# Filler memsets between the embedding gathers on the GpSimd queue

A Trainium2 kernel in raw Bass, reviewed for correctness before it was run.

## The reference

~~~python
import numpy as np
import jax
import jax.numpy as jnp
def _softmax(x, axis=-1):
    return jax.nn.softmax(x, axis=axis)
def _gelu(x):
    return jax.nn.gelu(x, approximate=True)
def _silu(x):
    return jax.nn.silu(x)
def _sigmoid(x):
    return jax.nn.sigmoid(x)
def _layernorm(x, axis=-1, eps=1e-05):
    m = jnp.mean(x, axis=axis, keepdims=True)
    v = jnp.var(x, axis=axis, keepdims=True)
    return (x - m) / jnp.sqrt(v + eps)
def _scatter_add(tgt, idx, src, axis=0):
    return tgt.at[idx].add(src)
def _segment_sum(src, seg, n):
    return jax.ops.segment_sum(src, seg, n)
kernel_name = 'mk_dlrm_tower_d1_rec_r8_8823ed'
def setup_inputs(seed: int=0):
    np.random.seed(seed)
    _w = jnp.asarray
    def _rec_inputs():
        import jax
        import jax.numpy as jnp
        _tk = jax.random.key(seed)
        dense_ctx = jax.random.normal(jax.random.fold_in(_tk, 190), (2048, 16), jnp.float32)
        ids = jnp.stack([jax.random.randint(jax.random.fold_in(_tk, 200 + f), (2048,), 0, v, jnp.int32) for f, v in enumerate([12500, 1000, 1250, 1000, 1000, 12500, 1250, 125000, 125000, 12500, 12500, 1000, 1250, 125000, 1250, 125000, 1250, 125000, 1000, 1250, 1250, 1250, 1250, 1000, 1000, 1250, 12500, 125000, 12500, 125000, 125000, 125000])], axis=1)
        tbl_0 = 0.05 * jax.random.normal(jax.random.fold_in(_tk, 500 + 0), (12500, 16), jnp.float32)
        tbl_1 = 0.05 * jax.random.normal(jax.random.fold_in(_tk, 500 + 1), (1000, 16), jnp.float32)
        tbl_2 = 0.05 * jax.random.normal(jax.random.fold_in(_tk, 500 + 2), (1250, 16), jnp.float32)
        tbl_3 = 0.05 * jax.random.normal(jax.random.fold_in(_tk, 500 + 3), (1000, 16), jnp.float32)
        tbl_4 = 0.05 * jax.random.normal(jax.random.fold_in(_tk, 500 + 4), (1000, 16), jnp.float32)
        tbl_5 = 0.05 * jax.random.normal(jax.random.fold_in(_tk, 500 + 5), (12500, 16), jnp.float32)
        tbl_6 = 0.05 * jax.random.normal(jax.random.fold_in(_tk, 500 + 6), (1250, 16), jnp.float32)
        tbl_7 = 0.05 * jax.random.normal(jax.random.fold_in(_tk, 500 + 7), (125000, 16), jnp.float32)
        tbl_8 = 0.05 * jax.random.normal(jax.random.fold_in(_tk, 500 + 8), (125000, 16), jnp.float32)
        tbl_9 = 0.05 * jax.random.normal(jax.random.fold_in(_tk, 500 + 9), (12500, 16), jnp.float32)
        tbl_10 = 0.05 * jax.random.normal(jax.random.fold_in(_tk, 500 + 10), (12500, 16), jnp.float32)
        tbl_11 = 0.05 * jax.random.normal(jax.random.fold_in(_tk, 500 + 11), (1000, 16), jnp.float32)
        tbl_12 = 0.05 * jax.random.normal(jax.random.fold_in(_tk, 500 + 12), (1250, 16), jnp.float32)
        tbl_13 = 0.05 * jax.random.normal(jax.random.fold_in(_tk, 500 + 13), (125000, 16), jnp.float32)
        tbl_14 = 0.05 * jax.random.normal(jax.random.fold_in(_tk, 500 + 14), (1250, 16), jnp.float32)
        tbl_15 = 0.05 * jax.random.normal(jax.random.fold_in(_tk, 500 + 15), (125000, 16), jnp.float32)
        tbl_16 = 0.05 * jax.random.normal(jax.random.fold_in(_tk, 500 + 16), (1250, 16), jnp.float32)
        tbl_17 = 0.05 * jax.random.normal(jax.random.fold_in(_tk, 500 + 17), (125000, 16), jnp.float32)
        tbl_18 = 0.05 * jax.random.normal(jax.random.fold_in(_tk, 500 + 18), (1000, 16), jnp.float32)
        tbl_19 = 0.05 * jax.random.normal(jax.random.fold_in(_tk, 500 + 19), (1250, 16), jnp.float32)
        tbl_20 = 0.05 * jax.random.normal(jax.random.fold_in(_tk, 500 + 20), (1250, 16), jnp.float32)
        tbl_21 = 0.05 * jax.random.normal(jax.random.fold_in(_tk, 500 + 21), (1250, 16), jnp.float32)
        tbl_22 = 0.05 * jax.random.normal(jax.random.fold_in(_tk, 500 + 22), (1250, 16), jnp.float32)
        tbl_23 = 0.05 * jax.random.normal(jax.random.fold_in(_tk, 500 + 23), (1000, 16), jnp.float32)
        tbl_24 = 0.05 * jax.random.normal(jax.random.fold_in(_tk, 500 + 24), (1000, 16), jnp.float32)
        tbl_25 = 0.05 * jax.random.normal(jax.random.fold_in(_tk, 500 + 25), (1250, 16), jnp.float32)
        tbl_26 = 0.05 * jax.random.normal(jax.random.fold_in(_tk, 500 + 26), (12500, 16), jnp.float32)
        tbl_27 = 0.05 * jax.random.normal(jax.random.fold_in(_tk, 500 + 27), (125000, 16), jnp.float32)
        tbl_28 = 0.05 * jax.random.normal(jax.random.fold_in(_tk, 500 + 28), (12500, 16), jnp.float32)
        tbl_29 = 0.05 * jax.random.normal(jax.random.fold_in(_tk, 500 + 29), (125000, 16), jnp.float32)
        tbl_30 = 0.05 * jax.random.normal(jax.random.fold_in(_tk, 500 + 30), (125000, 16), jnp.float32)
        tbl_31 = 0.05 * jax.random.normal(jax.random.fold_in(_tk, 500 + 31), (125000, 16), jnp.float32)
        _rk = jax.random.fold_in(_tk, 7)
        W_top1 = 0.0441942 * jax.random.normal(jax.random.fold_in(_tk, 801), (512, 512), jnp.float32)
        W_top2 = 0.0441942 * jax.random.normal(jax.random.fold_in(_tk, 802), (512, 256), jnp.float32)
        W_top3 = 0.0625 * jax.random.normal(jax.random.fold_in(_tk, 803), (256, 1), jnp.float32)
        b_top1 = jnp.zeros((512,), jnp.float32)
        b_top2 = jnp.zeros((256,), jnp.float32)
        return (dense_ctx, ids, tbl_0, tbl_1, tbl_2, tbl_3, tbl_4, tbl_5, tbl_6, tbl_7, tbl_8, tbl_9, tbl_10, tbl_11, tbl_12, tbl_13, tbl_14, tbl_15, tbl_16, tbl_17, tbl_18, tbl_19, tbl_20, tbl_21, tbl_22, tbl_23, tbl_24, tbl_25, tbl_26, tbl_27, tbl_28, tbl_29, tbl_30, tbl_31, W_top1, b_top1, W_top2, b_top2, W_top3)
    dense_ctx, ids, tbl_0, tbl_1, tbl_2, tbl_3, tbl_4, tbl_5, tbl_6, tbl_7, tbl_8, tbl_9, tbl_10, tbl_11, tbl_12, tbl_13, tbl_14, tbl_15, tbl_16, tbl_17, tbl_18, tbl_19, tbl_20, tbl_21, tbl_22, tbl_23, tbl_24, tbl_25, tbl_26, tbl_27, tbl_28, tbl_29, tbl_30, tbl_31, W_top1, b_top1, W_top2, b_top2, W_top3 = _rec_inputs()
    def _L0_rec_setup():
        import jax, jax.numpy as jnp
        import numpy as np
        def _pair_indices(num_fields: int):
            row, col = ([], [])
            for i in range(num_fields - 1):
                for j in range(i + 1, num_fields):
                    row.append(i)
                    col.append(j)
            return (np.asarray(row, dtype=np.int32), np.asarray(col, dtype=np.int32))
        key = jax.random.key(seed)
        B, F, D = (2048, 32, 16)
        x = jax.random.normal(key, (B, F, D), dtype=jnp.float32)
        return {'x': x}
    _L0_rec_all = _L0_rec_setup()
    _L0_rec_in = {k: v for k, v in _L0_rec_all.items() if k in ()}
    del _L0_rec_all
    return {'dense_ctx': dense_ctx, 'ids': ids, 'tbl_0': tbl_0, 'tbl_1': tbl_1, 'tbl_2': tbl_2, 'tbl_3': tbl_3, 'tbl_4': tbl_4, 'tbl_5': tbl_5, 'tbl_6': tbl_6, 'tbl_7': tbl_7, 'tbl_8': tbl_8, 'tbl_9': tbl_9, 'tbl_10': tbl_10, 'tbl_11': tbl_11, 'tbl_12': tbl_12, 'tbl_13': tbl_13, 'tbl_14': tbl_14, 'tbl_15': tbl_15, 'tbl_16': tbl_16, 'tbl_17': tbl_17, 'tbl_18': tbl_18, 'tbl_19': tbl_19, 'tbl_20': tbl_20, 'tbl_21': tbl_21, 'tbl_22': tbl_22, 'tbl_23': tbl_23, 'tbl_24': tbl_24, 'tbl_25': tbl_25, 'tbl_26': tbl_26, 'tbl_27': tbl_27, 'tbl_28': tbl_28, 'tbl_29': tbl_29, 'tbl_30': tbl_30, 'tbl_31': tbl_31, 'W_top1': W_top1, 'b_top1': b_top1, 'W_top2': W_top2, 'b_top2': b_top2, 'W_top3': W_top3}
def reference(dense_ctx, ids, tbl_0, tbl_1, tbl_2, tbl_3, tbl_4, tbl_5, tbl_6, tbl_7, tbl_8, tbl_9, tbl_10, tbl_11, tbl_12, tbl_13, tbl_14, tbl_15, tbl_16, tbl_17, tbl_18, tbl_19, tbl_20, tbl_21, tbl_22, tbl_23, tbl_24, tbl_25, tbl_26, tbl_27, tbl_28, tbl_29, tbl_30, tbl_31, W_top1, b_top1, W_top2, b_top2, W_top3):
    import jax
    import jax.numpy as jnp
    def _L0_rec_ref(x):
        import jax, jax.numpy as jnp
        import numpy as np
        def _pair_indices(num_fields: int):
            row, col = ([], [])
            for i in range(num_fields - 1):
                for j in range(i + 1, num_fields):
                    row.append(i)
                    col.append(j)
            return (np.asarray(row, dtype=np.int32), np.asarray(col, dtype=np.int32))
        num_fields = x.shape[1]
        row, col = _pair_indices(num_fields)
        return jnp.sum(x[:, row, :] * x[:, col, :], axis=2)
    e = jnp.stack([tbl_0[ids[:, 0]], tbl_1[ids[:, 1]], tbl_2[ids[:, 2]], tbl_3[ids[:, 3]], tbl_4[ids[:, 4]], tbl_5[ids[:, 5]], tbl_6[ids[:, 6]], tbl_7[ids[:, 7]], tbl_8[ids[:, 8]], tbl_9[ids[:, 9]], tbl_10[ids[:, 10]], tbl_11[ids[:, 11]], tbl_12[ids[:, 12]], tbl_13[ids[:, 13]], tbl_14[ids[:, 14]], tbl_15[ids[:, 15]], tbl_16[ids[:, 16]], tbl_17[ids[:, 17]], tbl_18[ids[:, 18]], tbl_19[ids[:, 19]], tbl_20[ids[:, 20]], tbl_21[ids[:, 21]], tbl_22[ids[:, 22]], tbl_23[ids[:, 23]], tbl_24[ids[:, 24]], tbl_25[ids[:, 25]], tbl_26[ids[:, 26]], tbl_27[ids[:, 27]], tbl_28[ids[:, 28]], tbl_29[ids[:, 29]], tbl_30[ids[:, 30]], tbl_31[ids[:, 31]]], axis=1)
    z = _L0_rec_ref(e)
    z = z.reshape(z.shape[0], -1)
    h = jnp.concatenate([z, dense_ctx], axis=1)
    h = jnp.maximum(h @ W_top1 + b_top1, 0.0)
    h = jnp.maximum(h @ W_top2 + b_top2, 0.0)
    y = h @ W_top3
    return y
_drawn_inputs = setup_inputs
def setup_inputs(seed=0):
    import zlib
    import numpy as np
    out = dict(_drawn_inputs(seed))
    spreads = {'b_top1': (0.0, 0.1), 'b_top2': (0.0, 0.1)}
    factors = {'tbl_0': 5.13,
     'tbl_1': 4.794,
     'tbl_2': 4.543,
     'tbl_3': 4.594,
     'tbl_4': 3.864,
     'tbl_5': 4.949,
     'tbl_6': 4.526,
     'tbl_7': 4.033,
     'tbl_8': 4.548,
     'tbl_9': 4.489,
     'tbl_10': 4.592,
     'tbl_11': 4.315,
     'tbl_12': 4.014,
     'tbl_13': 4.257,
     'tbl_14': 4.562,
     'tbl_15': 4.513,
     'tbl_16': 4.159,
     'tbl_17': 4.793,
     'tbl_18': 4.109,
     'tbl_19': 4.501,
     'tbl_20': 4.148,
     'tbl_21': 4.351,
     'tbl_22': 4.544,
     'tbl_23': 4.689,
     'tbl_24': 4.824,
     'tbl_25': 4.17,
     'tbl_26': 4.571,
     'tbl_27': 4.422,
     'tbl_28': 4.644,
     'tbl_29': 4.452,
     'tbl_30': 4.512,
     'tbl_31': 5.047}
    for name, (base, spread) in spreads.items():
        noise = np.random.default_rng([zlib.crc32(name.encode()), seed]).standard_normal(out[name].shape)
        drawn = base * np.exp(spread * noise) if base else spread * noise
        out[name] = jnp.asarray(drawn.astype(out[name].dtype))
    for name, factor in factors.items():
        out[name] = (out[name] * factor).astype(out[name].dtype)
    return out
~~~

## The kernel before

This version passed the check below.

Parts that the change does not touch are left out, as marked.

~~~python
from contextlib import ExitStack
import concourse.bass as bass
from concourse import mybir
P = 128
B, F, D = 2048, 32, 16
N_DENSE, H1, H2 = 16, 512, 256
N_PAIRS = F * (F - 1) // 2
TILES = B // P
CHUNKS = (N_PAIRS + N_DENSE) // P
LAST = N_PAIRS - (CHUNKS - 1) * P
F32 = mybir.dt.float32
BF16 = mybir.dt.bfloat16
F16 = mybir.dt.float16
I32 = mybir.dt.int32
ALU = mybir.AluOpType
ACT = mybir.ActivationFunctionType
AX = mybir.AxisListType
VOCABS = [12500, 1000, 1250, 1000, 1000, 12500, 1250, 125000, 125000, 12500, 12500, 1000, 1250, 125000, 1250, 125000,
          1250, 125000, 1000, 1250, 1250, 1250, 1250, 1000, 1000, 1250, 12500, 125000, 12500, 125000, 125000, 125000]
SMALL = [f for f in range(F) if VOCABS[f] == 1250] + [f for f in range(F) if VOCABS[f] == 1000]
LARGE = [f for f in range(F) if f not in SMALL]
FIELDS = SMALL + LARGE
S = len(SMALL)
TENS = sum(VOCABS[f] == 1250 for f in SMALL)
EIGHTS = S - TENS
ROWS = 125
CANDS = [VOCABS[f] // ROWS for f in SMALL]
CAND_AT = [sum(CANDS[:i]) for i in range(S + 1)]
N_CANDS = CAND_AT[S]
SLOTS = max(CANDS)
FAR = -2.0 ** 126
ROUNDS = [(0, 3), (3, 3), (6, 2), (8, 2), (10, 4), (14, 3)]
PARTS = 3
SUB = 16
EVEN = ROWS // 16 * 16
STRETCHES = [(0, 9), (9, 8)]
TURNED = 4
GROUPS = [7, 5, 3]
GROUP_AT = [S + sum(GROUPS[:g]) for g in range(len(GROUPS) + 1)]
SHIFTS = (S - 1) // 2
CIRCLES = [(GROUPS[0] - 1) // 2, (GROUPS[1] - 1) // 2, 0]
SMALL_PLACE = SHIFTS
PLACES = [SHIFTS + GROUP_AT[g] + sum(CIRCLES[:g + 1]) for g in range(len(GROUPS))]
N_PLACES = SHIFTS + F + sum(CIRCLES)
PAIR_AT = [0, S * SHIFTS]
for g_, n_ in enumerate(GROUPS):
    PAIR_AT.append(PAIR_AT[-1] + n_ * GROUP_AT[g_])
    PAIR_AT.append(PAIR_AT[-1] + n_ * (n_ - 1) // 2)
TURN_SUMS = 3
SUM_AT = TURN_SUMS * P
N_SUMS = N_PAIRS - SUM_AT
LAST_PIECES = [(1, 0, 3), (1, 3, 2), (2, 0, 1), (2, 1, 1), (2, 2, 1)]
def mlp_input_rows():
    rows = []
    def pair(i, j):
        a, b = sorted((FIELDS[i], FIELDS[j]))
        rows.append(a * (2 * F - a - 1) // 2 + b - a - 1)
    for k in range(SHIFTS, 0, -1):
        for i in range(S):
            pair(i, (i - k) % S)
    for a, n, circle in zip(GROUP_AT, GROUPS, CIRCLES):
        for j in range(a, a + n):
            for i in range(a):
                pair(j, i)
        if circle:
            for k in range(circle, 0, -1):
                for i in range(n):
                    pair(a + i, a + (i - k) % n)
        else:
            for k in range(1, n):
                for i in range(n - k):
                    pair(a + i, a + i + k)
    assert sorted(rows) == list(range(N_PAIRS))
    return rows + list(range(N_PAIRS, N_PAIRS + N_DENSE))
def runs_of(fields):
    runs = []
    for pos, f in enumerate(fields):
        if runs and runs[-1][1] + runs[-1][2] == f:
            runs[-1][2] += 1
        else:
            runs.append([pos, f, 1])
    return runs
def dlrm_tower(nc, dense, ids, small_ids, ids_dram, tables, w1, b1, w2, b2, w3, out):
    with ExitStack() as ctx:
        def sb(name, shape, dt=F32):
            return ctx.enter_context(nc.sbuf_tensor(name, shape, dt))
        def sem(name):
            return ctx.enter_context(nc.semaphore(name))
        emb = sb("emb", [P, TILES, N_PLACES * D])
        idx = sb("idx", [P, TILES, F], I32)
        tab = sb("tab", [ROWS, N_CANDS * D])
        parts = sb("parts", [ROWS, PARTS, N_CANDS * D], BF16)
        ids_flat = sb("ids_flat", [P, S, SUB], I32)
        groups_int = sb("groups_int", [P, S, SUB], I32)
        groups_f16 = sb("groups_f16", [P, S, SUB], F16)
        gids = sb("gids", [P, 2, S * P], F16)
        distance = sb("distance", [ROWS, S * P], BF16)
        onehot = sb("onehot", [ROWS, 2, S, P], BF16)
        row_int = sb("row_int", [P, 1], I32)
        row = sb("row", [P, 1])
        minus_row = sb("minus_row", [P, 1])
        row_ten_int = sb("row_ten_int", [P, 1], I32)
        row_ten = sb("row_ten", [P, 1])
        one = sb("one", [P, 1])
        scrap = sb("scrap", [P, 1])
        cand_int = sb("cand_int", [P, SLOTS], I32)
        field_int = sb("field_int", [P, TENS, SLOTS], I32)
        place_int = sb("place_int", [P, TENS * SLOTS], I32)
        same_field = sb("same_field", [P, TENS * SLOTS])
        same_place = sb("same_place", [P, TENS * SLOTS])
        others = sb("others", [P, TENS * SLOTS], BF16)
        far_ten = sb("far_ten", [P, TENS * D * SLOTS], BF16)
        far_eight = sb("far_eight", [P, EIGHTS * D * CANDS[TENS]], BF16)
        tenth = sb("tenth", [P, TILES, F], I32)
        of_ten = sb("of_ten", [P, TILES, F])
        of_eight = sb("of_eight", [P, TILES, F], I32)
        mask = sb("mask", [P, TILES, S * SLOTS], BF16)
        named_ten = sb("named_ten", [P, B], BF16)
        named_eight = sb("named_eight", [P, B], BF16)
        prod = sb("prod", [P, N_PAIRS * D])
        z_last = sb("z_last", [P, 2, (CHUNKS - TURN_SUMS) * P])
        zT = sb("zT", [P, 2, CHUNKS, P])
        h1T = sb("h1T", [P, H1 // P, P])
        h2T = sb("h2T", [P, H2 // P, P])
        y = sb("y", [1, B])
        w1_sb = sb("w1_sb", [P, CHUNKS, H1])
        w2_sb = sb("w2_sb", [P, H1 // P, H2])
        w3_sb = sb("w3_sb", [P, H2 // P])
        b1_sb = sb("b1_sb", [P, H1 // P])
        b2_sb = sb("b2_sb", [P, H2 // P])
        ident = sb("ident", [P, P])
        ident_bf = sb("ident_bf", [P, P], BF16)
        bank = ctx.enter_context(nc.psum_tensor("bank", [P, 8, 512], F32))
        Z_BANK, E_BANK, H1_BANK, H2_BANK, LOOK_BANK = 0, 2, 3, 5, 6
        Y_COL = 2 * P
        END_H1_BANK, END_H2_BANK = (3, 4, 6, 7), (5, 0)
        CAND_BANK, CAND_COL = 3, 400
        WAKE_BANK, WAKES = 5, 12
        TURN_BANK = [(6, 7), (3, 4), (5, 3), (4, 5)]
        first_ids_loaded = sem("first_ids_loaded")
        ids_loaded = sem("ids_loaded")
        flat_loaded = sem("flat_loaded")
        w_loaded = sem("w_loaded")
        dense_loaded = [sem(f"dense_loaded{i}") for i in range(2)]
        ident_zeroed = sem("ident_zeroed")
        ident_ready = sem("ident_ready")
        ident_bf_ready = sem("ident_bf_ready")
        iotas_made = sem("iotas_made")
        ones_made = sem("ones_made")
        consts_made = sem("consts_made")
        row_steps = sem("row_steps")
        others_steps = sem("others_steps")
        groups_steps = sem("groups_steps")
        groups_stored = sem("groups_stored")
        gids_loaded = [sem(f"gids_loaded{i}") for i in range(2)]
        cand_steps = sem("cand_steps")
        masks_made = sem("masks_made")
        awake = sem("awake")
        mask_turned = sem("mask_turned")
        named_made = sem("named_made")
        tab_loaded = [sem(f"tab_loaded{i}") for i in range(len(ROUNDS))]
        tab_copied = sem("tab_copied")
        first_rest = sem("first_rest")
        second_part = sem("second_part")
        parts_made = sem("parts_made")
        first_onehot = sem("first_onehot")
        distance_made = sem("distance_made")
        onehot_made = sem("onehot_made")
        looked = sem("looked")
        picked = sem("picked")
        wrapped = sem("wrapped")
        landed = [[sem(f"landed{g}_{i}") for i in range(2)] for g in range(len(GROUPS))]
        last_landed = [sem(f"last_landed{i}") for i in range(len(LAST_PIECES))]
        e_copied = sem("e_copied")
        made = sem("made")
        last_made = sem("last_made")
        summed = sem("summed")
        z_summed = sem("z_summed")
        z_copied = sem("z_copied")
        h1_ready = sem("h1_ready")
        h1_done = sem("h1_done")
        h1_end = sem("h1_end")
        h2_ready = sem("h2_ready")
        h2_done = sem("h2_done")
        h2_end = sem("h2_end")
        y_ready = sem("y_ready")
        y_copied = sem("y_copied")
        stored = sem("stored")
        dense_v = dense.rearrange("(t p) m -> p t m", p=P)
        scratch = ids_dram[0:1, :, :].rearrange("k f b -> (k f b)")
        def cols_of(r):
            first, n = ROUNDS[r]
            return slice(CAND_AT[first] * D, CAND_AT[first + n] * D)
        def width_of(r):
            first, n = ROUNDS[r]
            return (CAND_AT[first + n] - CAND_AT[first]) * D
        def emb_at(t, place, n):
            return emb[:, bass.ds(t, 1), place * D:(place + n) * D]
        def strided(a, dims):
            return bass.AP(tensor=a.tensor, offset=a.offset, ap=[a.ap[0]] + dims)
        SMALL_STEP, GROUP0_STEP, CIRCLE0_STEP, GROUP1_STEP, CIRCLE1_STEP, BANK_STEP, LAST_STEP = range(7)
        STEPS = 7
        COPIES = 3
        LAST_TILE = TILES - 1
        def steps_done(t, step):
            return STEPS * t + step + 1
        def copies_done(t, copy):
            return COPIES * t + copy + 1
        def chunks_done(t, c):
            return CHUNKS * t + c + 1
        SUMS = 2
        def sums_done(t, k):
            return SUMS * t + k + 1
        def rounds_done(t, r):
            return len(ROUNDS) * t + r + 1
        def stretches_done(t, k):
            return len(STRETCHES) * (t - 1) + k + 1
        block = ctx.enter_context(nc.Block())
        def load_tables(eng, r, skip=0, count=None):
            first, n = ROUNDS[r]
            for i in range(first + skip, first + (count or n)):
                rows = tables[SMALL[i]].rearrange("(p x) d -> p (x d)", x=CANDS[i])
                at = slice(CAND_AT[i] * D, CAND_AT[i + 1] * D)
                eng.dma_start(tab[0:EVEN, at], rows[0:EVEN, :]).then_inc(tab_loaded[r], 16)
                eng.dma_start(tab[EVEN:ROWS, at], rows[EVEN:ROWS, :]).then_inc(tab_loaded[r], 16)
        @block.sync
        def _(sp):
            sp.dma_start(ids_flat[:], small_ids.rearrange("f (p n) -> p f n", n=SUB)).then_inc(flat_loaded, 16)
            load_tables(sp, 0)
            def load_gids(t):
                sp.dma_start(gids[:, t % 2, :], scratch[t * S * P:(t + 1) * S * P].rearrange("(o x) -> o x", o=1)
                             .to_broadcast([P, S * P])).then_inc(gids_loaded[t % 2], 16)
            def load_dense(t):
                sp.dma_start(z_last[:, t % 2, N_SUMS:N_SUMS + N_DENSE], dense_v[:, t, :]
                             ).then_inc(dense_loaded[t % 2], 16)
            sp.wait_ge(groups_steps, 4)
            sp.dma_start(scratch.rearrange("(p x) -> p x", p=P), groups_f16[:].rearrange("p f n -> p (f n)")
                         ).then_inc(groups_stored, 16)
            load_tables(sp, 2)
            load_tables(sp, 4, 0, 2)
            sp.wait_ge(groups_stored, 16)
            load_gids(0)
            load_tables(sp, 4, 2)
            load_tables(sp, 5)
            load_gids(1)
            load_dense(0)
            load_dense(1)
            sp.dma_start(w1_sb[:], w1.rearrange("(c p) n -> p c n", p=P)).then_inc(w_loaded, 16)
            sp.dma_start(w2_sb[:], w2.rearrange("(c p) n -> p c n", p=P)).then_inc(w_loaded, 16)
            sp.dma_start(w3_sb[:], w3).then_inc(w_loaded, 16)
            sp.dma_start(b1_sb[:], b1).then_inc(w_loaded, 16)
            sp.dma_start(b2_sb[:], b2).then_inc(w_loaded, 16)
            sp.wait_ge(first_onehot, 1)
            load_gids(2)
            for t in range(2, TILES):
                if t + 1 < TILES:
                    sp.wait_ge(distance_made, stretches_done(t - 1, len(STRETCHES) - 1))
                    load_gids(t + 1)
                sp.wait_ge(summed, chunks_done(t - 2, CHUNKS - 1))
                load_dense(t)
            out_row = out.rearrange("b o -> o b")
            sp.wait_ge(y_copied, TILES)
            sp.dma_start(out_row[:, 0:LAST_TILE * P], y[:, 0:LAST_TILE * P]).then_inc(stored, 16)
            sp.wait_ge(y_copied, TILES + 1)
            sp.dma_start(out_row[:, LAST_TILE * P:B], y[:, LAST_TILE * P:B]).then_inc(stored, 16)
            sp.wait_ge(stored, 32)
        @block.gpsimd
        def _(pool):
            nc.gpsimd.iota(row_int[:], pattern=[[1, 1]], base=0, channel_multiplier=1).then_inc(iotas_made, 1)
            nc.gpsimd.iota(cand_int[:], pattern=[[1, SLOTS]], base=0, channel_multiplier=0).then_inc(iotas_made, 1)
            nc.gpsimd.iota(field_int[:], pattern=[[1, TENS], [0, SLOTS]], base=0, channel_multiplier=0
                           ).then_inc(iotas_made, 1)
            nc.gpsimd.iota(place_int[:], pattern=[[1, TENS * SLOTS]], base=0, channel_multiplier=0
                           ).then_inc(iotas_made, 1)
            nc.gpsimd.memset(ident[:], 0.0).then_inc(ident_zeroed, 1)
            pool.wait_ge(ident_zeroed, 1)
            nc.gpsimd.affine_select(out=ident[:], in_=ident[:], compare_op=ALU.not_equal, fill=1.0, base=0,
                                    pattern=[[-1, P]], channel_multiplier=1).then_inc(ident_ready, 1)
            pool.wait_ge(first_ids_loaded, 16)
            for t in range(TILES):
                if t == 1:
                    pool.wait_ge(ids_loaded, 16)
                for g, n in enumerate(GROUPS):
                    if t >= 2:
                        pool.wait_ge(landed[g][t % 2], t // 2 * 16 * n)
                    for i in range(n):
                        f = FIELDS[GROUP_AT[g] + i]
                        at = (PLACES[g] + i) * D
                        done = landed[g][t % 2]
                        if t == LAST_TILE:
                            for k, (group, first, count) in enumerate(LAST_PIECES):
                                if group == g and first <= i < first + count:
                                    done = last_landed[k]
                        nc.gpsimd.indirect_dma_start(
                            emb[:, t, at:at + D], None, tables[f],
                            bass.IndirectOffsetOnAxis(ap=idx[:, t, f:f + 1], axis=0)
                        ).then_inc(done, 16)
        @block.vector
        def _(dve):
            nc.vector.memset(one[:], 1.0).then_inc(ones_made, 1)
            nc.vector.memset(y[:, 0:1], 0.0).then_inc(y_copied, 1)
            nc.vector.memset(y[:, 1:2], 0.0).then_inc(h1_done, 2)
            dve.wait_ge(iotas_made, 4)
            nc.vector.tensor_copy(row[:], row_int[:]).then_inc(row_steps, 1)
            nc.vector.tensor_scalar(minus_row[:], row_int[:], -1.0, None, ALU.mult).then_inc(consts_made, 1)
            nc.vector.tensor_copy(bank[:, CAND_BANK, CAND_COL:CAND_COL + SLOTS], cand_int[:]).then_inc(consts_made, 1)
            nc.vector.tensor_scalar(row_ten_int[:], row_int[:], 6554, None, ALU.mult).then_inc(row_steps, 1)
            dve.wait_ge(row_steps, 2)
            nc.vector.tensor_scalar(row_ten_int[:], row_ten_int[:], 16, None, ALU.logical_shift_right
                                    ).then_inc(row_steps, 1)
            dve.wait_ge(row_steps, 3)
            nc.vector.tensor_copy(row_ten[:], row_ten_int[:]).then_inc(row_steps, 1)
            dve.wait_ge(row_steps, 4)
            nc.vector.tensor_scalar(same_field[:], field_int[:].rearrange("p f c -> p (f c)"), row_ten[:], FAR,
                                    ALU.is_equal, ALU.mult).then_inc(others_steps, 1)
            nc.vector.tensor_scalar(same_place[:], place_int[:], row[:], -FAR, ALU.is_equal, ALU.mult
                                    ).then_inc(others_steps, 1)
            dve.wait_ge(others_steps, 2)
            nc.vector.tensor_tensor(others[:], same_field[:], same_place[:], ALU.add).then_inc(others_steps, 1)
            dve.wait_ge(others_steps, 3)
            for far, fields, n in ((far_ten, TENS, SLOTS), (far_eight, EIGHTS, CANDS[TENS])):
                nc.vector.tensor_copy(far[:].rearrange("p (f d c) -> p f d c", d=D, c=n),
                                      strided(others[:], [[SLOTS, fields], [0, D], [1, n]])).then_inc(others_steps, 1)
            dve.wait_ge(ident_ready, 1)
            nc.vector.tensor_copy(ident_bf[:], ident[:]).then_inc(ident_bf_ready, 1)
            dve.wait_ge(flat_loaded, 16)
            nc.vector.tensor_scalar(groups_int[:, 0:TENS, :], ids_flat[:, 0:TENS, :], 6554, None, ALU.mult
                                    ).then_inc(groups_steps, 1)
            nc.vector.tensor_scalar(groups_int[:, TENS:S, :], ids_flat[:, TENS:S, :], 3, None,
                                    ALU.logical_shift_right).then_inc(groups_steps, 1)
            dve.wait_ge(groups_steps, 2)
            nc.vector.tensor_scalar(groups_int[:, 0:TENS, :], groups_int[:, 0:TENS, :], 16, None,
                                    ALU.logical_shift_right).then_inc(groups_steps, 1)
            dve.wait_ge(groups_steps, 3)
            nc.vector.tensor_copy(groups_f16[:], groups_int[:]).then_inc(groups_steps, 1)
            def candidates(first, end, steps):
                tiles = slice(first, end)
                nc.vector.tensor_scalar(tenth[:, tiles, :], idx[:, tiles, :], 6554, None, ALU.mult
                                        ).then_inc(cand_steps, 1)
                nc.vector.tensor_scalar(of_eight[:, tiles, :], idx[:, tiles, :], 7, None, ALU.bitwise_and)
                dve.wait_ge(cand_steps, steps + 1)
                nc.vector.tensor_scalar(tenth[:, tiles, :], tenth[:, tiles, :], 16, None, ALU.logical_shift_right
                                        ).then_inc(cand_steps, 1)
                dve.wait_ge(cand_steps, steps + 2)
                nc.vector.scalar_tensor_tensor(out=of_ten[:, tiles, :], in0=tenth[:, tiles, :], scalar=-10.0,
                                               in1=idx[:, tiles, :], op0=ALU.mult, op1=ALU.add
                                               ).then_inc(cand_steps, 1)
                dve.wait_ge(cand_steps, steps + 3)
                for at0, fields, cand in ((0, SMALL[0:TENS], of_ten), (TENS, SMALL[TENS:S], of_eight)):
                    for pos, f, count in runs_of(fields):
                        at = (at0 + pos) * SLOTS
                        c = cand[:, tiles, f:f + count]
                        number = bank[:, CAND_BANK, CAND_COL:CAND_COL + SLOTS]
                        nc.vector.tensor_tensor(
                            mask[:, tiles, at:at + count * SLOTS].rearrange("p t (f c) -> p t f c", c=SLOTS),
                            strided(c, [c.ap[1], c.ap[2], [0, SLOTS]]),
                            strided(number, [[0, end - first], [0, count], [1, SLOTS]]), ALU.is_equal
                        ).then_inc(masks_made, 1)
            dve.wait_ge(first_ids_loaded, 16)
            dve.wait_ge(ids_loaded, 16)
            dve.wait_ge(consts_made, 2)
            candidates(0, TURNED, 0)
            def rest_after_first(r):
                dve.wait_ge(tab_copied, 2 * r + 2)
                left = bank[0:ROWS, r, 0:width_of(r)]
                nc.vector.tensor_tensor(left, left, parts[:, 0, cols_of(r)], ALU.subtract).then_inc(first_rest, 1)
            def third_part(r):
                dve.wait_ge(second_part, r + 1)
                nc.vector.tensor_tensor(parts[:, 2, cols_of(r)], bank[0:ROWS, r, 0:width_of(r)],
                                        parts[:, 1, cols_of(r)], ALU.subtract).then_inc(parts_made, 1)
            def onehot_of_first():
                dve.wait_ge(gids_loaded[0], 16)
                nc.vector.tensor_scalar(onehot[:, 0, :, :].rearrange("p f (j n) -> p f j n", n=SUB),
                                        gids[0:ROWS, 0, :].rearrange("p (j f n) -> p f j n", f=S, n=SUB),
                                        row[0:ROWS, :], None, ALU.is_equal).then_inc(first_onehot, 1)
            def pick(t, r, look_bank=None):
                dve.wait_ge(looked, rounds_done(t, r))
                first, n = ROUNDS[r]
                from_bank = LOOK_BANK + r % 2 if look_bank is None else look_bank
                nc.vector.tensor_reduce(
                    emb_at(t, SMALL_PLACE + first, n).rearrange("p a x -> p (a x)"),
                    bank[:, from_bank, 0:width_of(r)].rearrange("p (x c) -> p x c", c=CANDS[first]),
                    AX.X, ALU.max).then_inc(picked, 1)
            def small_products(t, after=True):
                dve.wait_ge(e_copied, copies_done(t, 0))
                dve.wait_ge(wrapped, t + 1)
                if after:
                    dve.wait_ge(summed, chunks_done(t - 1, 1))
                nc.vector.tensor_tensor(
                    prod[:, 0:PAIR_AT[1] * D].rearrange("p (k x) -> p k x", k=SHIFTS),
                    strided(bank[:, E_BANK, 0:S * D], [[0, SHIFTS], [1, S * D]]),
                    strided(emb_at(t, 0, SHIFTS + S), [[D, SHIFTS], [1, S * D]]), ALU.mult).then_inc(made, 1)
            def group_with_before(t, g, first, n):
                a = GROUP_AT[g]
                at = PAIR_AT[1 + 2 * g] + first * a
                return nc.vector.tensor_tensor(
                    prod[:, at * D:(at + n * a) * D].rearrange("p (j i d) -> p j i d", j=n, d=D),
                    strided(emb_at(t, PLACES[g] + first, n), [[D, n], [0, a], [1, D]]),
                    strided(bank[:, E_BANK, 0:a * D], [[0, n], [D, a], [1, D]]), ALU.mult)
            def circle(t, g):
                a, n, k = GROUP_AT[g], GROUPS[g], CIRCLES[g]
                at = PAIR_AT[2 + 2 * g]
                return nc.vector.tensor_tensor(
                    prod[:, at * D:(at + k * n) * D].rearrange("p (k x) -> p k x", k=k),
                    strided(bank[:, E_BANK, a * D:(a + n) * D], [[0, k], [1, n * D]]),
                    strided(emb_at(t, PLACES[g] - k, k + n), [[D, k], [1, n * D]]), ALU.mult)
            def last_group_inside(t):
                g = len(GROUPS) - 1
                at = PAIR_AT[2 + 2 * g]
                for k in range(1, GROUPS[g]):
                    n = GROUPS[g] - k
                    last = nc.vector.tensor_tensor(
                        prod[:, at * D:(at + n) * D],
                        strided(emb_at(t, PLACES[g], n), [[1, n * D]]),
                        strided(emb_at(t, PLACES[g] + k, n), [[1, n * D]]), ALU.mult)
                    at += n
                return last
            def sum_pairs(t, place, first, end):
                nc.vector.tensor_reduce(z_last[:, place, first - SUM_AT:end - SUM_AT],
                                        prod[:, first * D:end * D].rearrange("p (a d) -> p a d", d=D),
                                        AX.X, ALU.add).then_inc(z_summed, 1)
            def window(t, place, lands, before=1, look=True, last=False):
                small_products(t, before > 0)
                if before == 0:
                    candidates(TURNED, TILES, 3)
                if look:
                    pick(t + 1, 0)
                    pick(t + 1, 1)
                dve.wait_ge(landed[0][place], lands * 16 * GROUPS[0])
                group_with_before(t, 0, 0, GROUPS[0]).then_inc(made, 1)
                if look:
                    pick(t + 1, 2)
                    pick(t + 1, 3)
                dve.wait_ge(e_copied, copies_done(t, 1))
                if before > 0:
                    dve.wait_ge(summed, chunks_done(t - 1, TURN_SUMS - 1))
                    dve.wait_ge(z_summed, sums_done(t - 1, 1))
                circle(t, 0).then_inc(made, 1)
                if last:
                    return
                dve.wait_ge(landed[1][place], lands * 16 * GROUPS[1])
                group_with_before(t, 1, 0, GROUPS[1]).then_inc(made, 1)
                if look:
                    pick(t + 1, 4)
                    pick(t + 1, 5)
                dve.wait_ge(e_copied, copies_done(t, 2))
                circle(t, 1).then_inc(made, 1)
                dve.wait_ge(made, steps_done(t, CIRCLE1_STEP))
                if before > 1:
                    dve.wait_ge(summed, chunks_done(t - 2, CHUNKS - 1))
                sum_pairs(t, place, SUM_AT, PAIR_AT[5])
                dve.wait_ge(landed[2][place], lands * 16 * GROUPS[2])
                group_with_before(t, 2, 0, GROUPS[2]).then_inc(made, 1)
                last_group_inside(t).then_inc(made, 1)
                dve.wait_ge(made, steps_done(t, LAST_STEP))
                sum_pairs(t, place, PAIR_AT[5], N_PAIRS)
            def last_fields(t, place):
                def piece(k):
                    g, first, n = LAST_PIECES[k]
                    dve.wait_ge(last_landed[k], 16 * n)
                    return group_with_before(t, g, first, n)
                row2 = GROUP_AT[2]
                dve.wait_ge(summed, chunks_done(t - 2, CHUNKS - 1))
                piece(0)
                piece(1).then_inc(made, 1)
                dve.wait_ge(e_copied, copies_done(t, 2))
                circle(t, 1)
                piece(2).then_inc(last_made, 1)
                dve.wait_ge(last_made, 1)
                sum_pairs(t, place, SUM_AT, PAIR_AT[5] + row2)
                piece(3)
                piece(4)
                last_group_inside(t).then_inc(last_made, 1)
                dve.wait_ge(last_made, 2)
                sum_pairs(t, place, PAIR_AT[5] + row2, N_PAIRS)
            rest_after_first(0)
            for r in range(len(ROUNDS)):
                if r + 1 < len(ROUNDS):
                    rest_after_first(r + 1)
                third_part(r)
                if r == 2:
                    onehot_of_first()
                if r > 2:
                    pick(0, r - 3, look_bank=r - 3)
            for r in range(len(ROUNDS) - 3, len(ROUNDS)):
                pick(0, r, look_bank=r)
            window(0, 0, 1, before=0)
            window(1, 1, 1, before=1)
            with dve.Fori(0, (TILES - 4) // 2) as j:
                window(2 * j + 2, 0, j + 2, before=2)
                window(2 * j + 3, 1, j + 2, before=2)
            window(TILES - 2, 0, TILES // 2, before=2)
            window(LAST_TILE, 1, TILES // 2, before=2, look=False, last=True)
            last_fields(LAST_TILE, 1)
            t = LAST_TILE
            dve.wait_ge(w_loaded, 80)
            for k, n in enumerate((1, 3)):
                dve.wait_ge(h1_ready, 4 * t + n + 1)
# ... lines 499 to 504 left out
        def _(pe):
# ... lines 506 to 631 left out
            window(TILES - 2, 0, TILES // 2 - 1, ahead=False)
            t = LAST_TILE
            sum_chunk(t - 1, 0, 2, GROUP1_STEP)
            layer2(t - 2)
# ... lines 636 to 682 left out
        def _(act):
# ... lines 684 to 813 left out
            window(TILES - 2, 0, 0, ahead=False)
            t = LAST_TILE
            relu2(t - 2, 0)
            relu2(t - 2, 1)
# ... lines 818 to 844 left out
def kernel(**inputs):
# ... lines 846 to 850 left out
    def given(name, a):
        a = np.ascontiguousarray(a)
        arrays[name] = a
        return nc.dram_tensor(name, a.shape, mybir.dt.from_np(a.dtype), kind="ExternalInput").ap()
# ... lines 855 to 863 left out
    args["ids_dram"] = nc.dram_tensor("small_ids_f16", (2, len(SMALL), B), F16, kind="Internal").ap()
    out = nc.dram_tensor("y_out", (B, 1), F32, kind="ExternalOutput").ap()
# ... lines 866 to 869 left out
~~~

## The change

The change spaces out the indirect gathers that GpSimd issues for the fifteen large-vocabulary fields. After each gather of every tile but the last, GpSimd zeroes a private scratch tile, `pace`, so that descriptor generation runs at a steadier rate and other DMA traffic can get through. The last tile is left unpaced so that its rows land as early as possible. No result depends on `pace`.

~~~diff
--- before.py
+++ after.py
@@ -102,8 +102,9 @@
         row_ten_int = sb("row_ten_int", [P, 1], I32)
         row_ten = sb("row_ten", [P, 1])
         one = sb("one", [P, 1])
         scrap = sb("scrap", [P, 1])
+        pace = sb("pace", [P, P])
         cand_int = sb("cand_int", [P, SLOTS], I32)
         field_int = sb("field_int", [P, TENS, SLOTS], I32)
         place_int = sb("place_int", [P, TENS * SLOTS], I32)
         same_field = sb("same_field", [P, TENS * SLOTS])
@@ -294,8 +295,10 @@
                         nc.gpsimd.indirect_dma_start(
                             emb[:, t, at:at + D], None, tables[f],
                             bass.IndirectOffsetOnAxis(ap=idx[:, t, f:f + 1], axis=0)
                         ).then_inc(done, 16)
+                        if t < LAST_TILE:
+                            nc.gpsimd.memset(pace[:], 0.0)
         @block.vector
         def _(dve):
             nc.vector.memset(one[:], 1.0).then_inc(ones_made, 1)
             nc.vector.memset(y[:, 0:1], 0.0).then_inc(y_copied, 1)
~~~

## The check

The check is the build for the chip, then a run in the instruction-level simulator with its race detector on. The run must end, and the outputs must be finite and agree with the reference within bounds. The ways it can end:

A. it passes
B. a data race: two accesses to the same memory (SBUF, PSUM or DRAM) that nothing orders, a PSUM bank conflict among them
C. a semaphore race: a wait that different increments can meet, or an increment or clear that is not ordered with a wait and can change what the wait sees
D. deadlock or hang: instructions wait on each other for ever, whether the build finds the cycle, the simulator stops, or the run times out
E. NaN or inf turns up in an output or on the way
F. wrong values: finite, but they differ from the reference by more than the check allows
G. a read of memory that was never written or still holds another tile's data, or an access out of bounds
H. the build refuses the kernel: no space, an operand or instruction that the hardware rules do not allow, or a check of the builder such as low-precision accumulation
I. the chip stops the program with an error

## The review, before the run

The change touches one new SBUF tensor and one instruction stream, so the review follows `pace` first and then what the extra instructions could disturb.

**`pace`, write after write.** The only writer is `nc.gpsimd.memset(pace[:], 0.0)`, and nothing reads the tensor. Each of tiles 0 to 14 issues 7 + 5 + 3 = 15 gathers, so the memset runs 225 times. Every one covers the same [128, 128] fp32 bytes. The memset carries no `.then_inc`, and no wait on its completion stands between one memset and the next. For tiles 0 and 1 the `landed` wait is skipped by `if t >= 2`. The first two memsets are therefore separated only by an `indirect_dma_start`, which does not wait for the memset before it.

On silicon this should be harmless. Each Q7 core writes its own 16 partitions in its own order, and every write is zero. The check has a race detector, however, and the open question is whether program order on one engine counts as order for two writes.

The passing code suggests it may not:
- `dve.wait_ge(z_summed, sums_done(t - 1, 1))` guards a conflict that lies wholly on the Vector engine. `sum_pairs` of tile t-1 reads `prod` pairs 384 to 495. `group_with_before(t, 1, ...)` then overwrites pairs 276 to 395.
- The two start-up memsets, on `y[:, 0:1]` and `y[:, 1:2]`, use separate columns although both only prime semaphores.
- `pool.wait_ge(ident_zeroed, 1)` stands between two GpSimd instructions on `ident`, though that case is also a read after write.

The Trainium skill's GPSIMD Engine Reference says that consecutive Pool instructions are not a barrier between the cores. The hazard it measures is a read of another core's partitions, not a repeated write. This is the place that deserves the least trust.

**Later waits do not repair it.** For t >= 2, `pool.wait_ge(landed[g][t % 2], t // 2 * 16 * n)` waits for gathers, not memsets. Even if those waits ordered earlier memsets, the fifteen of tile 0 come before any of them.

**Semaphore counts.** The memset increments nothing. `landed[g][t % 2]` still gains 16·n per tile of its parity, and the vector waits `lands * 16 * GROUPS[g]` are unchanged. The last tile still diverts its groups 1 and 2 to `last_landed`, and the new `if t < LAST_TILE` adds nothing there. Safe.

**Deadlock.** The memsets wait on nothing and the gathers keep their order. Delaying a gather delays only consumers that already wait for it. 225 short memsets cannot stall the run. Safe.

**Space.** The declared tensors come to about 185,400 bytes per partition. The largest are `emb` at 46,080, `prod` at 31,744 and `parts` at 14,976. `pace` adds 512 bytes, well under the roughly 208 KiB usable on this chip. Safe.

**Operand rules.** `pace` is an fp32 SBUF tile of 128 partitions, and memset is a GpSimd instruction already used on `ident` in the same shape and dtype. No PSUM is touched. Safe.

**Names and scope.** `LAST_TILE` is defined before the block and `t` is a Python loop variable, so the condition is resolved at build time. Safe.

**Gather addresses and reuse.** Each gather writes `emb[:, t, at:at + D]`, a place of its own for each tile. The index waits `first_ids_loaded` and `ids_loaded` still precede the gathers. The memsets cannot overwrite `idx` or `emb`, because `pace` is a separate allocation. Safe.

**Uninitialised reads and numerics.** Nothing reads `pace`, so NaN fill and value errors have no path to `y`. Port contention between GpSimd and Vector changes time only, and the other engines' waits are untouched.

The verdict rests on whether unsynchronised writes from one engine to the same bytes are accepted. The style of the surrounding code points to a strict detector. Strict FIFO issue on one engine is a real argument the other way.

Chances: A 41%, B 53%, C 1%, D 1%, E 0.5%, F 1%, G 0.5%, H 1.5%, I 0.5%.

Forecast: B.

## The result

The version failed with a data race.

~~~text
RaceCondition: Single-core race (core 0)
WRITE(pace) without proper synchronization with prior op WRITE(pace) which is Pool instruction #13, but this WRITE is only synchronized with Pool instructions through #10.
Prior Instruction I-165 :  PL Memset out=[dt.float32@pace_set:[[128, 128], [1, 128]]] mode=Const constant=0 
Current Instruction I-169 :  PL Memset out=[dt.float32@pace_set:[[128, 128], [1, 128]]] mode=Const constant=0 
~~~

## The repair

A later version passed the same check. Against the failing version:

~~~diff
--- before.py
+++ after.py
@@ -97,19 +97,18 @@
         distance = sb("distance", [ROWS, S * P], BF16)
         onehot = sb("onehot", [ROWS, 2, S, P], BF16)
         row_int = sb("row_int", [P, 1], I32)
         row = sb("row", [P, 1])
         minus_row = sb("minus_row", [P, 1])
         row_ten_int = sb("row_ten_int", [P, 1], I32)
         row_ten = sb("row_ten", [P, 1])
         one = sb("one", [P, 1])
         scrap = sb("scrap", [P, 1])
-        pace = sb("pace", [P, P])
         cand_int = sb("cand_int", [P, SLOTS], I32)
         field_int = sb("field_int", [P, TENS, SLOTS], I32)
         place_int = sb("place_int", [P, TENS * SLOTS], I32)
         same_field = sb("same_field", [P, TENS * SLOTS])
         same_place = sb("same_place", [P, TENS * SLOTS])
         others = sb("others", [P, TENS * SLOTS], BF16)
         far_ten = sb("far_ten", [P, TENS * D * SLOTS], BF16)
         far_eight = sb("far_eight", [P, EIGHTS * D * CANDS[TENS]], BF16)
         tenth = sb("tenth", [P, TILES, F], I32)
@@ -194,18 +193,19 @@
             return slice(CAND_AT[first] * D, CAND_AT[first + n] * D)
         def width_of(r):
             first, n = ROUNDS[r]
             return (CAND_AT[first + n] - CAND_AT[first]) * D
         def emb_at(t, place, n):
             return emb[:, bass.ds(t, 1), place * D:(place + n) * D]
         def strided(a, dims):
             return bass.AP(tensor=a.tensor, offset=a.offset, ap=[a.ap[0]] + dims)
         SMALL_STEP, GROUP0_STEP, CIRCLE0_STEP, GROUP1_STEP, CIRCLE1_STEP, BANK_STEP, LAST_STEP = range(7)
+        GROUP_STEPS = [GROUP0_STEP, GROUP1_STEP, BANK_STEP]
         STEPS = 7
         COPIES = 3
         LAST_TILE = TILES - 1
         def steps_done(t, step):
             return STEPS * t + step + 1
         def copies_done(t, copy):
             return COPIES * t + copy + 1
         def chunks_done(t, c):
             return CHUNKS * t + c + 1
@@ -277,33 +277,31 @@
             pool.wait_ge(ident_zeroed, 1)
             nc.gpsimd.affine_select(out=ident[:], in_=ident[:], compare_op=ALU.not_equal, fill=1.0, base=0,
                                     pattern=[[-1, P]], channel_multiplier=1).then_inc(ident_ready, 1)
             pool.wait_ge(first_ids_loaded, 16)
             for t in range(TILES):
                 if t == 1:
                     pool.wait_ge(ids_loaded, 16)
                 for g, n in enumerate(GROUPS):
                     if t >= 2:
-                        pool.wait_ge(landed[g][t % 2], t // 2 * 16 * n)
+                        pool.wait_ge(made, steps_done(t - 2, GROUP_STEPS[g]))
                     for i in range(n):
                         f = FIELDS[GROUP_AT[g] + i]
                         at = (PLACES[g] + i) * D
                         done = landed[g][t % 2]
                         if t == LAST_TILE:
                             for k, (group, first, count) in enumerate(LAST_PIECES):
                                 if group == g and first <= i < first + count:
                                     done = last_landed[k]
                         nc.gpsimd.indirect_dma_start(
                             emb[:, t, at:at + D], None, tables[f],
                             bass.IndirectOffsetOnAxis(ap=idx[:, t, f:f + 1], axis=0)
                         ).then_inc(done, 16)
-                        if t < LAST_TILE:
-                            nc.gpsimd.memset(pace[:], 0.0)
         @block.vector
         def _(dve):
             nc.vector.memset(one[:], 1.0).then_inc(ones_made, 1)
             nc.vector.memset(y[:, 0:1], 0.0).then_inc(y_copied, 1)
             nc.vector.memset(y[:, 1:2], 0.0).then_inc(h1_done, 2)
             dve.wait_ge(iotas_made, 4)
             nc.vector.tensor_copy(row[:], row_int[:]).then_inc(row_steps, 1)
             nc.vector.tensor_scalar(minus_row[:], row_int[:], -1.0, None, ALU.mult).then_inc(consts_made, 1)
             nc.vector.tensor_copy(bank[:, CAND_BANK, CAND_COL:CAND_COL + SLOTS], cand_int[:]).then_inc(consts_made, 1)
~~~

## Which parts matter

Each of these was run through the same check:

- only the part of the repair at lines 203 to 203 (from `STEPS = 7`) of the failing version: failed with a data race, as before
- only the part of the repair at lines 299 to 300 (from `if t < LAST_TILE:`) of the failing version: passed the check

## Why

**The fault.** The change adds two lines inside the gather loop:

`if t < LAST_TILE:`
`nc.gpsimd.memset(pace[:], 0.0)`

Each memset writes all of `pace`, the same 128 rows of 128 fp32 values. There are 15 gathers in each of tiles 0 to 14, so there are 225 such writes. The memset has no `.then_inc`, and after it Pool issues only further gathers and memsets, so no increment on a later Pool compute instruction reports its completion either. Between two memsets of one group stands only an `indirect_dma_start` on another tensor, whose `done` semaphore counts that gather.

**How the message arises.** Both instructions printed are Pool memsets, I-165 and I-169, with identical output patterns `dt.float32@pace_set:[[128, 128], [1, 128]]`. The detector says the earlier one is Pool instruction #13, while the later one is synchronised with Pool instructions only through #10. Since #13 lies after #10, the earlier write is not known to be complete when the later one starts. Being issued later on the same engine did not count as order here.

For tiles 0 and 1 the `if t >= 2` test skips the loop's `landed` waits. The only waits left there are for the loading of the ids. From tile 2 on, the `landed` waits count gathers, not memsets.

**What the repair does.** It has four pieces.

- Removing the `if t < LAST_TILE:` line and the memset under it. Run alone, this passed. It is sufficient, and it leaves `pace` declared but never written.
- Adding `GROUP_STEPS = [GROUP0_STEP, GROUP1_STEP, BANK_STEP]`. Run alone, this failed with a data race as before. It is only a Python list.
- Replacing the `landed` wait by `pool.wait_ge(made, steps_done(t - 2, GROUP_STEPS[g]))`. Alone, this was not run. The removal passed without it, so it is not needed. By the code, it makes the gathers of tile t wait for Vector products of tile t - 2. It adds no wait in tiles 0 and 1 and no completion signal to any memset.
- Deleting the declaration of `pace`. Alone, this was not run, and it could not stand while the memset still names the tensor. It is tidying after the removal.

**Cure or silence.** The removal is a real cure of the reported conflict: the repeated writes are gone, and with them the filler work that spaced the gathers. The new `made` wait holds the gathers back by Vector progress instead, which is a separate scheduling choice and not part of the fix.

A repair that keeps the filler could have every memset increment one added semaphore and have Pool wait for the count so far before the next memset. That is not run.

**What is not settled.** The numbers #13 and #10 are not tied here to particular gathers, nor is it shown which wait gives order through #10. The detector stopped at this report, so the failing run does not show whether the rest would have passed. The run with only the memset removed shows that the remaining code does.

## On a chip

By the code this would do no harm to values on a chip: nothing reads `pace`, and every write stores zero. The Trainium skill's GPSIMD Engine Reference says each Q7 core serves its own 16 partitions and that consecutive Pool instructions are no barrier between cores; the stale bytes it measured need a read of another core's partitions, which does not occur here. No run on a chip is shown.

## The review in hindsight

The forecast was right and named the cause. The deciding step was to ask what lies between two memsets: "The memset carries no `.then_inc`, and no wait on its completion stands between one memset and the next." The review then turned to the passing code for signs that same-engine order must be made explicit, and found the `z_summed` wait on Vector and the separate columns of `y`.

Closing the `landed` waits was also sound: they count gathers, and tiles 0 and 1 skip them.

One weakness is that the examples quoted are a write after a read, two writes to separate columns, and the `ident` case, where `affine_select` both reads and rewrites what the memset wrote. None shows two writes of the same bytes being ordered with no read involved, and A kept 41%. The review noted that the `ident` case is also a read after write.

## What to carry to other kernels

When an instruction is added only as filler or for pacing on an engine other than TensorE, whose matmuls complete in program order, treat its dummy output as a real buffer: a second write to the same bytes needs proof that the first has completed, even on one engine and even if nobody reads it. In a kernel with hand-written semaphores, an instruction without `.then_inc` gives later code no count of its own to wait for, so check what else, if anything, reports its completion; issue order on GpSimd did not satisfy this detector. Do not count on waits for neighbouring DMAs to cover it: in this kernel the `landed` waits count gathers, not memsets.
